# A change to a kernel

A Trainium2 kernel in raw Bass. Each change is traced through the code before it is run; then its result is given, and at the end why.

## The inputs

From the reference program:

~~~python
kernel_name = 'mk_conv_attn_hybrid_d2_conv_nchw512_r4_dbc99f'
~~~

The reference program's inputs, by name, type and shape:

~~~text
x: float32 [16, 128, 28, 28]
L0_conv_dw_w: float32 [128, 1, 3, 3]
L0_conv_dw_b: float32 [128]
L0_conv_bn1_g: float32 [128]
L0_conv_bn1_b: float32 [128]
L0_conv_bn1_m: float32 [128]
L0_conv_bn1_v: float32 [128]
L0_conv_pw_w: float32 [128, 128, 1, 1]
L0_conv_pw_b: float32 [128]
L0_conv_bn2_g: float32 [128]
L0_conv_bn2_b: float32 [128]
L0_conv_bn2_m: float32 [128]
L0_conv_bn2_v: float32 [128]
L1_attn_Wq: float32 [128, 128]
L1_attn_Wk: float32 [128, 128]
L1_attn_Wv: float32 [128, 128]
L1_ffn_Wr: float32 [128, 8]
L1_ffn_W1: float32 [8, 128, 512]
L1_ffn_b1: float32 [8, 512]
L1_ffn_W2: float32 [8, 512, 128]
L1_ffn_b2: float32 [8, 128]
~~~

## The kernel

This version passes the check below. Parts that the changes do not touch are left out, as marked.

~~~python
from contextlib import ExitStack
import concourse.bass as bass
from concourse import mybir
F32 = mybir.dt.float32
F16 = mybir.dt.float16
BF16 = mybir.dt.bfloat16
I32 = mybir.dt.int32
U32 = mybir.dt.uint32
ALU = mybir.AluOpType
ACT = mybir.ActivationFunctionType
AX = mybir.AxisListType
P = 128
IMAGES, SIDE = 16, 28
L = SIDE * SIDE
HALF = L // 2
TOKENS = IMAGES * L
TT, NT = 112, 7
PAD = SIDE + 2
TAPS = 9
PARTS, GROUP_CHANNELS = 4, 32
PLANE = PAD * PAD
EPS = 1e-5
GROUP = 4
DW_THRESH, PW_THRESH = 4.0, 0.001
Q_THRESH, K_THRESH, V_THRESH = 0.25, 0.25, 0.3
E, HID = 8, 512
FC = HID // P
WSCALE = 64.0
TILE = 256
REGION = TOKENS + TILE
TILES = (2 * TOKENS + E * (TILE - 1)) // TILE
# ... lines 32 to 36 left out
BANK = 512
DEEP = 4
# ... lines 39 to 45 left out
SUM_DEEP, SUM_AHEAD = 4, 2
# ... lines 47 to 56 left out
WEIGHTS_FROM, WEIGHTS_TO = 1, E + 1
CHANNEL_PARAMETERS = ("dw_b", "pw_b", "bn1_g", "bn1_b", "bn1_m", "bn1_v", "bn2_g", "bn2_b", "bn2_m", "bn2_v")
GN = 2 * NT
LOGITS = NT * P
# ... lines 61 to 64 left out
DVE_STEPS = {"x": 4, "norm": 7, "z": 16}
def build(nc, a, out):
# ... lines 67 to 72 left out
    with ExitStack() as ctx:
# ... lines 74 to 77 left out
        psum = [ctx.enter_context(nc.psum_tensor(f"pair_{n}", [P, 2 * BANK], F32)) for n in "abcd"]
        pa, pb, pc, pd = psum
        ident = sb("ident", [P, P], F32)
        ident16 = sb("ident16", [P, P], F16)
        group_avg = sb("group_avg", [P, P], F32)
        before = sb("before", [P, P], BF16)
# ... lines 84 to 94 left out
        avg_all = sb("avg_all", [P, P], F32)
# ... lines 96 to 112 left out
        gs = sb("gs", [P, 32], F32)
# ... lines 114 to 131 left out
        sq = part(L // 2).bitcast(BF16)
        sk = part(L // 2).bitcast(BF16)
        sv = part(NT * P // 2)[0:TT, :].bitcast(BF16)
        seen_g = sb("seen_g", [P, NT * (L + TT)], BF16)
        seen = seen_g[0:TT, :]
        t2 = part(2 * L).rearrange("p (u l) -> p u l", u=2)
        t2_all = sb("t2_all", [P, IMAGES * L], F32)
        staged = t2_all[:, IMAGES * L - 2 * E * HID:IMAGES * L].rearrange("p (n e h) -> p n e h", n=2, e=E)
# ... lines 140 to 182 left out
        S = {n: sem(n) for n in (
            "w_loaded", "pool_const", "w_turned", "w_copied", "consts_ready", "bn_var", "bn_root",
            "dve_taps", "taps_ready", "dve_set", "b2_split", "b2_moved",
            "x_loaded_0", "x_loaded_1", "again_0", "again_1", "gstat_ready", "gmean_ready", "gvar_ready", "xn_ready", "xhi_ready", "xlo_ready", "plane_out", "stacked_0", "stacked_1", "tile_gate", "plane_gate", "conv_ready",
            "h1_ready", "pwm_ready", "pw_ready", "h2_ready", "x1_ready",
            "stats1_ready", "stats2_ready", "var_ready", "root_ready", "norm_ready",
# ... lines 189 to 204 left out
        PAIRS = IMAGES // 2
        def some(value):
            return not (isinstance(value, int) and value <= 0)
        class Step:
            def __init__(self, k, j, u, held=False):
                self.k, self.j, self.u, self.held = k, j, u, held
            def image(self, d):
                if isinstance(self.k, int) and not 0 <= self.k - d < IMAGES:
                    return None
                if isinstance(self.k, int) and self.held != (d == 4 and self.k - d >= HELD):
                    return None
                return self.k - d, self.j + (self.u - d) // 2, (self.u - d) % 2
            def normed(self):
                return self.image(0) or self.image(2) or self.image(4)
        def held_step(i):
            return Step(i + 4, (i + 4) // 2, i % 2, held=True)
        def steps(eng, body, end=STEPS):
# ... lines 222 to 226 left out
            for k in range(LOOP_TO, end):
                body(Step(k, k // 2, k % 2))
        def with_weights(step):
            return isinstance(step.k, int) and WEIGHTS_FROM <= step.k < WEIGHTS_TO
        def table(engine, entries, t, count, most):
            if isinstance(t, int):
                count = min(count, TILES - t)
            return nc.values_load_multi_w_load_instructions(
                entries[0:1, bass.ds(t, count)], engines=[engine], min_val=0, max_val=most,
                skip_runtime_bounds_check_because="VectorE has bounded every entry of the tables")[1]
        def batch_of(t):
# ... lines 238 to 243 stand in the diff
            with nc.allow_non_contiguous_dma(reason="small parameters"):
                for n, name in enumerate(("L1_attn_Wq", "L1_attn_Wk", "L1_attn_Wv")):
                    sp.dma_start(w_raw[:, n, :], a[name]).then_inc(S["w_loaded"], 16)
# ... lines 247 to 257 left out
            for e in range(E):
                sp.dma_start(staged[:, 0, e, :], a["L1_ffn_W1"][e]).then_inc(S["stage_loaded"], 16)
                sp.dma_start(staged[:, 1, e, :].rearrange("p (f d) -> p f d", f=FC),
                             a["L1_ffn_W2"][e].rearrange("(f p) d -> p f d", p=P)).then_inc(S["stage_loaded"], 16)
            sp.wait_ge(S["pad_ready"], 3)
            spare = TILES - LEAST_TILES + 1
# ... lines 264 to 266 left out
            def gate(name, value):
                sp.wait_ge(S[name], value)
                sp.sem_inc(S["plane_gate"], 1)
            def stack_planes(i, j, u):
                if some(64 * j):
                    gate(f"stacked_{u}", 64 * j)
                if some(i - 1):
                    gate("conv_ready", i - 1)
                gate("xhi_ready", i + 1)
                gate("xlo_ready", i + 1)
# ... lines 277 to 281 left out
            def body(step):
                j = step.j
                if with_weights(step):
                    n = step.k - WEIGHTS_FROM
                    sp.wait_ge(S["w_mean"], n + 1)
                    sp.dma_start(staged[P - 1:P, 0, n, :], a["L1_ffn_b1"][n:n + 1]).then_inc(S["b1_loaded"], 16)
                    if n == E - 1:
                        sp.wait_ge(S["w_lo_ready"], 2 * E)
                if step.image(3):
                    i, _, u = step.image(3)
                    sp.wait_ge(S["t2_ready"], i + 1)
                    sp.dma_start(t2_all[:, bass.ds(i * L, L)], t2[:, u, :]).then_inc(S[f"t2_kept_{u}"], 16)
# ... lines 294 to 350 left out
            sp.wait_ge(S["h_ready"], 2 * TILES)
# ... lines 352 to 358 left out
        def _(pool):
# ... lines 360 to 406 left out
            def gate(name, value):
                pool.wait_ge(S[name], value)
                pool.sem_inc(S["gates"], 1)
            rows_end = pool.to_reg(XROWS - 1)
            table_end = pool.to_reg(2 * TOKENS - 1)
            def body(step):
                if step.image(0):
                    i, _, u = step.image(0)
                    gate("xhi_ready", i + 1)
                    G.tensor_tensor(padx[:, 1, 1:1 + SIDE, 1:1 + SIDE], xn64[:, :].rearrange("p (h w) -> p h w", w=SIDE),
                                    padx[:, 0, 1:1 + SIDE, 1:1 + SIDE], ALU.subtract).then_inc(S["xlo_ready"], 1)
                if not step.image(4):
                    return
                i, j, u = step.image(4)
                pool.wait_ge(S["hi_ready"], i + 1)
                G.tensor_tensor(rows[:, u, :, P:2 * P], xf[:, :, :], rows[:, u, :, 0:P], ALU.subtract).then_inc(S["lo_ready"], 1)
# ... lines 423 to 425 left out
            def rows_whole(i):
                gate("lo_ready", i + 1)
                gate("rows_ready", i + 1)
            def send_rows(u, t):
                for k in range(2):
                    pool.indirect_dma_start(
                        xs, bass.IndirectOffsetOnAxis(ap=pos[:, u, t, k:k + 1].bitcast(U32), axis=0),
                        rows[:, u, t, :].bitcast(U32), None, bounds_check=rows_end, oob_is_err=False).then_inc(S[f"sent_{u}"], 16)
# ... lines 434 to 441 stand in the diff
                        y[:, t % STORE_DEEP, s, :], None, bounds_check=table_end, oob_is_err=False).then_inc(S[f"stored_{place}"], 16)
            for t in range(TILES):
                for i in range(HELD, IMAGES):
# ... lines 445 to 451 left out
        def _(pe):
            T = nc.tensor
            pe.wait_ge(S["pool_const"], POOL_CONSTS)
            pe.wait_ge(S["w_loaded"], 16 * W_LOADS)
            for n in range(4):
                last = T.transpose(pa[:, n * P:(n + 1) * P], w_raw[:, n, :], ident[:])
            last.then_inc(S["w_turned"], 1)
# ... lines 459 to 478 stand in the diff
                    ky, kx = tap // 3, tap % 3
                    for h in range(2):
                        for g in range(PARTS):
                            last = T.matmul(pa[g * GROUP_CHANNELS:(g + 1) * GROUP_CHANNELS, h * BANK:h * BANK + HALF], tap_w[:, g, tap, :],
                                            stacked_rows[:, u, g, ky + 14 * h:ky + 14 * h + 14, kx:kx + SIDE],
                                            start=(tap == 0), stop=(tap == TAPS - 1), tile_position=(0, g * GROUP_CHANNELS))
                if end == TAPS:
                    last.then_inc(S["conv_ready"], 1)
            def pointwise(i):
                pe.wait_ge(S["pwm_ready"], i + 1)
                pe.wait_ge(S["h1_ready"], i + 1)
# ... lines 490 to 500 stand in the diff
                last.then_inc(S["t1_ready"], 1)
            def turn_xn(i):
                pe.wait_ge(S["xn1_ready"], i + 1)
                for t in range(NT):
                    last = T.transpose(pb[:, t * P:t * P + TT], xn[:, t, :], ident[0:TT, 0:TT])
                last.then_inc(S["xnt_ready"], 1)
            def project(i, w, ready):
# ... lines 508 to 520 stand in the diff
                pe.wait_ge(S["sq_ready"], i + 1)
                project(i, 1, "k_ready")
            def values(i):
# ... lines 524 to 553 stand in the diff
                        l0 = max(t * TT, h * HALF)
                        last = T.matmul(pc[:, h * BANK + l0 - h * HALF:h * BANK + HALF], sv[:, t * P:(t + 1) * P],
# ... lines 556 to 568 stand in the diff
            def rank(i, pair):
                pe.wait_ge(S["xn2_ready"], i + 1)
                pe.wait_ge(S["chosen_ready"], i + 1)
                T.matmul(pair[:, 0:(NT + 1) * E], before[0:TT, :], chosen[:, :], start=True, stop=False)
                for t in range(NT):
                    n_after = NT - t
                    last = T.matmul(pair[:, (t + 1) * E:(NT + 1) * E].rearrange("p (t e) -> p t e", e=E), ones[0:TT, :],
                                    chosen[:, t * E:(t + 1) * E].rearrange("p (k e) -> p k e", k=1).broadcast_to([TT, n_after, E]),
                                    start=False, stop=(t == NT - 1))
# ... lines 578 to 623 stand in the diff
                pe.wait_ge(S["rank_read"], i)
                pe.wait_ge(S["xn2_ready"], i)
                pe.wait_ge(S["t2_ready"], i + 1)
                for t in range(NT):
                    T.transpose(pa[0:TT, t * P:(t + 1) * P], t2[:, i % 2, t * TT:(t + 1) * TT], ident[:])
                for t in range(NT):
                    last = T.matmul(pa[0:TT, LOGITS + t * E:LOGITS + (t + 1) * E], t2[:, i % 2, t * TT:(t + 1) * TT], wr_c[:], start=True, stop=True)
                last.then_inc(S["t2t_ready"], 1)
# ... lines 632 to 634 left out
            pe.wait_ge(S["rank_read"], HELD)
            def hidden(t):
                w0 = experts[t] * HID
                hp, slot = (pb, pc)[t % 2], t % DEEP
                if some(2 * (t - 1)):
                    pe.wait_ge(S["g_ready"], 2 * (t - 1))
                pe.wait_ge(S[f"xrt_loaded_{slot}"], 16 * (t // DEEP) + 16)
                for f in range(FC):
                    for m, (wp, xp) in enumerate(((0, 0), (0, 1), (1, 0))):
                        last = T.matmul(hp[:, f * TILE:(f + 1) * TILE], w1[:, wp, bass.ds(w0 + f * P, P)],
                                        xrt[:, slot, xp, :], start=(m == 0), stop=(m == 2))
                    if f % GELU_HALF == GELU_HALF - 1:
                        last.then_inc(S["h_ready"], 1)
            def output(t):
                w0, c0 = experts[t] * HID, experts[t] * P
                if some(t - 1):
                    pe.wait_ge(S["y_copied"], t - 1)
                pe.wait_ge(S["ghl_ready"], 2 * t + 2)
                for s in range(2):
                    b0 = (t % 2) * BANK + s * P
                    dst = pd[:, b0:b0 + P]
                    T.matmul(dst, two_rows[:], b2[:, bass.ds(c0, P)], start=True, stop=False)
                    for f in range(FC):
                        for m, (wp, gp) in enumerate(((0, 0), (1, 0), (0, 1))):
                            last = T.matmul(dst, ghl[:, t % 2, gp, f * TILE + s * P:f * TILE + (s + 1) * P],
                                            w2[:, wp, bass.ds(w0 + f * P, P)], start=False, stop=(f == FC - 1 and m == 2))
                last.then_inc(S["y_ready"], 1)
# ... lines 662 to 668 left out
            pe.wait_ge(S["t2_ready"], IMAGES)
            hidden(1)
            for t in range(TILES):
                for i in range(HELD, IMAGES):
                    if t == HELD_AT[i - HELD]:
                        held_t2(i)
                    if t == HELD_AT[i - HELD] + 8:
                        rank(i, pa)
                if t + 2 < TILES:
                    hidden(t + 2)
                if (t + 3) % TAKE == 0 and t + 3 < TILES:
                    take_experts(t + 3, min(TAKE, TILES - t - 3))
                output(t)
            def turn_sum(i):
                if some(i + 1 - SUM_DEEP):
                    pe.wait_ge(S["o_ready"], i + 1 - SUM_DEEP)
                pe.wait_ge(S["ysum_ready"], i + 1)
                for t in range(NT):
                    last = T.transpose(psum[i % SUM_DEEP][:, t * P:t * P + TT], ysum[:, i % SUM_DEEP, t, :], ident[0:TT, 0:TT])
                last.then_inc(S["yt_ready"], 1)
            for i in range(IMAGES):
                turn_sum(i)
        @block.scalar
        def _(act):
            A = nc.scalar
# ... lines 694 to 697 left out
            act.wait_ge(S["bn_var"], 1)
            A.activation(bn[:, :, 1], bn[:, :, 0], ACT.Sqrt).then_inc(S["bn_root"], 1)
# ... lines 700 to 709 stand in the diff
                A.activation(padx[:, 0, 1:1 + SIDE, 1:1 + SIDE], xn64[:, :].rearrange("p (h w) -> p h w", w=SIDE),
                             ACT.Identity).then_inc(S["xhi_ready"], 1)
            def first_relu(i):
                if some(i):
                    act.wait_ge(S["pw_ready"], i)
                act.wait_ge(S["conv_ready"], i + 1)
                A.activation(h1[:, :].rearrange("p (h c) -> p h c", h=2), halves(pa), ACT.Relu,
                             scale=bn[:, 0, 2:3], bias=bn[:, 0, 7:8]).then_inc(S["h1_ready"], 1)
            def second_relu(i):
                if some(i):
                    act.wait_ge(S["x1_ready"], i)
                act.wait_ge(S["pw_ready"], i + 1)
                A.activation(h2[:, :].rearrange("p (h c) -> p h c", h=2), halves(pa), ACT.Relu,
                             scale=bn[:, 1, 6:7], bias=bn[:, 1, 7:8]).then_inc(S["h2_ready"], 1)
            def norm_rows(out_, pair, n0, ts, done, width=P):
                for t in ts:
                    last = A.activation(out_[:, t, 0:width], pair[0:TT, t * P:t * P + width], ACT.Identity,
                                        scale=rstd[0:TT, n0 + t:n0 + t + 1], bias=shift[0:TT, n0 + t:n0 + t + 1])
                if NT - 1 in ts:
                    last.then_inc(S[done], 1)
            def copy_xt(i):
                if some(i):
                    act.wait_ge(S["v_ready"], i)
# ... lines 733 to 745 stand in the diff
                act.wait_ge(S["xn2_ready"], i + 1)
                A.activation(rows[:, u, :, 0:P], xf[:, :, :], ACT.Identity).then_inc(S["hi_ready"], 1)
            def high_weights(j):
                act.wait_ge(S["w_centred"], j + 1)
                act.wait_ge(S["b1_loaded"], 16 * j + 16)
                A.activation(w1[:, 0, bass.ds(j * HID, HID)], staged[:, 0, j, :], ACT.Copy, scale=WSCALE).then_inc(S["w_hi_ready"], 1)
                A.activation(w2[:, 0, bass.ds(j * HID, HID)], staged[:, 1, j, :], ACT.Copy, scale=WSCALE).then_inc(S["w_hi_ready"], 1)
            def deviations(step):
                act.wait_ge(S["var_ready"], step.k + 1)
                A.activation(root[:, :], var[:, :], ACT.Sqrt).then_inc(S["root_ready"], 1)
# ... lines 756 to 775 stand in the diff
                    if some(moe[0]):
# ... lines 777 to 782 stand in the diff
            act.wait_ge(S["tables_early"], 1)
            def half_of(tensor, t, h):
                return tensor[:, t % 2, GELU_HALF * h:GELU_HALF * (h + 1), :].rearrange("p f k -> p (f k)")
            def gelu(t):
                hp = (pb, pc)[t % 2]
                if some(2 * (t - 1)):
                    act.wait_ge(S["ghl_ready"], 2 * (t - 1))
                for h in range(2):
                    act.wait_ge(S["h_ready"], 2 * t + h + 1)
                    A.activation(half_of(g, t, h), hp[:, h * BANK:(h + 1) * BANK], ACT.Gelu, scale=1.0 / WSCALE).then_inc(S["g_ready"], 1)
            def high_half(t):
                if some(t - 1):
                    act.wait_ge(S["y_ready"], t - 1)
                for h in range(2):
                    act.wait_ge(S["g_ready"], 2 * t + h + 1)
                    A.activation(ghl[:, t % 2, 0, h * 2 * TILE:(h + 1) * 2 * TILE], half_of(g, t, h), ACT.Copy).then_inc(S["g_hi_ready"], 1)
            def gate_tanh(q, half):
                act.wait_ge(S["arg_ready"], q + 1)
                A.activation(tanh[:, half, :, :], arg[:, half, :, :], ACT.Tanh).then_inc(S["tanh_ready"], 1)
# ... lines 802 to 806 left out
            for t in range(TILES):
                for i in range(HELD, IMAGES):
# ... lines 809 to 827 left out
            for u in range(SUM_DEEP):
                act.wait_ge(S[f"out_{u}"], 16 * IMAGES // SUM_DEEP)
        @block.vector
        def _(dve):
# ... lines 832 to 854 left out
            V.tensor_scalar(bn[:, :, 0], chan_bn[:, :, 3], EPS, None, ALU.add).then_inc(S["bn_var"], 1)
# ... lines 856 to 863 left out
            V.tensor_copy(w_t[:, :, :].rearrange("p n c -> p (n c)"), pa[:, 0:4 * P]).then_inc(S["w_copied"], 1)
            V.tensor_tensor(wr_c[:, :], wr[:, :], pc[:, 0:E], ALU.subtract).then_inc(S["w_copied"], 1)
            V.tensor_scalar(bn[:, 0, 2:3], bn[:, 0, 6:7], 1.0 / (WSCALE * WSCALE), None, ALU.mult).then_inc(S["consts_ready"], 1)
            def make_taps():
# ... lines 868 to 872 left out
                link(V.tensor_tensor(dw64[half:P, :, :], dw64[half:P, :, :], dw16[half:P, :, :], ALU.subtract))
                V.tensor_tensor(tap_w[:, :, :, :].rearrange("p g t c -> p (g t) c"), bc_mid(same[:, :], PARTS * TAPS),
                                bc_last(dw64[:, :, :].rearrange("p g t -> p (g t)"), GROUP_CHANNELS), ALU.mult).then_inc(S["taps_ready"], 1)
            def group_sums(part, image):
                if not image:
                    return
                i, j, u = image
# ... lines 880 to 883 left out
                elif part == 1:
                    V.bn_stats(gst[:, 6:12], xb[:, u, HALF:L]).then_inc(S["dve_w"], 1)
                elif part == 2:
                    dve.wait_ge(S["dve_w"], 3 * i + 1)
                    V.tensor_tensor(gs[:, 0:4], stats[:, 1], stats[:, 1], ALU.mult).then_inc(S["dve_w"], 1)
                elif part == 3:
                    V.tensor_reduce(gs[:, 8:9], stats[:, 1], AX.X, ALU.add)
                elif part == 4:
                    dve.wait_ge(S["dve_w"], 3 * i + 2)
                    V.tensor_reduce(gs[:, 4:5], gs[:, 0:4], AX.X, ALU.add)
                elif part == 5:
                    V.tensor_reduce(gs[:, 5:6], stats[:, 2], AX.X, ALU.add).then_inc(S["dve_w"], 1)
                elif part == 6:
                    dve.wait_ge(S["dve_w"], 3 * i + 3)
                    V.scalar_tensor_tensor(out=gs[:, 9:10], in0=gs[:, 4:5], scalar=float(L // 4), in1=gs[:, 5:6],
# ... lines 899 to 907 stand in the diff
                for t in range(NT):
                    last = V.bn_stats(st[:, 6 * (n0 + t):6 * (n0 + t) + 6], pair[0:TT, t * P:(t + 1) * P])
                last.then_inc(S[done], 1)
            def variances(link, step):
                if step.image(2):
                    dve.wait_ge(S["stats1_ready"], step.image(2)[0] + 1)
                if step.image(4):
                    dve.wait_ge(S["stats2_ready"], step.image(4)[0] + 1)
                stats = st[:, :].rearrange("p (t k) -> p k t", k=6)
                V.tensor_tensor(ln[:, 0, :], stats[:, 1], stats[:, 4], ALU.add)
                V.tensor_tensor(ln[:, 2, :], stats[:, 2], stats[:, 5], ALU.add)
                link(V.tensor_tensor(ln[:, 1, :], stats[:, 1], stats[:, 4], ALU.subtract))
                link(V.tensor_tensor(ln[:, 3, :], ln[:, 1, :], ln[:, 1, :], ALU.mult))
                link(V.scalar_tensor_tensor(out=ln[:, 4, :], in0=ln[:, 3, :], scalar=P / 4.0, in1=ln[:, 2, :], op0=ALU.mult, op1=ALU.add))
                V.tensor_scalar(var[0:TT, 0:GN], ln[:, 4, :], 1.0 / P, EPS, ALU.mult, ALU.add).then_inc(S["var_ready"], 1)
            def scales(link, step, pair):
# ... lines 924 to 926 left out
                if step.image(0):
                    V.tensor_scalar(gs[:, 22:23], rstd[:, GN:GN + 1], WSCALE, None, ALU.mult)
                    V.scalar_tensor_tensor(out=shift[:, GN:GN + 1], in0=gs[:, 16:17], scalar=WSCALE, in1=rstd[:, GN:GN + 1],
                                           op0=ALU.mult, op1=ALU.mult)
                if step.image(4):
                    last_channel = pair[0:TT, 0:NT * P].rearrange("p (t c) -> p c t", c=P)[:, P - 1, :]
# ... lines 933 to 936 left out
            def mask_weights(i):
# ... lines 938 to 943 left out
                V.tensor_scalar(pw_masked[:], w_t[:, 3, :], gs[:, 25:26], None, ALU.mult).then_inc(S["pwm_ready"], 1)
            def add_block(i, j, u):
                link = Chain("dve_x", DVE_STEPS["x"] * i + 2)
                dve.wait_ge(S["h2_ready"], i + 1)
                link(V.tensor_reduce(gs[:, 26:27], h2[:, :], AX.X, ALU.max))
                link(V.tensor_scalar(gs[:, 27:28], gs[:, 26:27], PW_THRESH, None, ALU.is_ge))
                assert link.n + 2 == DVE_STEPS["x"], link.n
                dve.wait_ge(S[f"again_{u}"], 16 * j + 16)
                V.scalar_tensor_tensor(out=x1[:, u, :], in0=h2[:, :], scalar=gs[:, 27:28], in1=x1[:, u, :],
                                       op0=ALU.mult, op1=ALU.add).then_inc(S["x1_ready"], 1)
            def spikes(out_, in_, i, threshold, ready, done):
                dve.wait_ge(S[ready], i + 1)
                V.tensor_scalar(out_, in_, threshold, None, ALU.is_ge).then_inc(S[done], 1)
            def hide_later(i):
                if some(NT * i + NT):
                    dve.wait_ge(S["seen_ready"], NT * i + NT)
                diag = seen.rearrange("p (t k) -> p t k", k=L + TT)[:, :, 0:TT]
                V.tensor_tensor(diag, diag, bc_mid(causal[0:TT, :], NT), ALU.mult).then_inc(S["tri_ready"], 1)
            def add_attention(i, j, u):
                if some(16 * j):
                    dve.wait_ge(S[f"t2_kept_{u}"], 16 * j)
                dve.wait_ge(S["att_ready"], i + 1)
                dve.wait_ge(S["x1_ready"], i + 1)
                V.tensor_tensor(t2[:, u, :].rearrange("p (t h q) -> p h q t", t=NT, h=2),
                                pc[:, :].rearrange("p (h c) -> p h c", h=2)[:, :, 0:HALF].rearrange("p h (q t) -> p h q t", t=NT),
                                x1[:, u, :].rearrange("p (h q t) -> p h q t", h=2, t=NT), ALU.add).then_inc(S["t2_ready"], 1)
            def rt3(k):
                return rt[:, k, :].rearrange("p (t e) -> p t e", e=E)
            def pick(link, values, best, out_mask, parts, image):
                link(V.tensor_reduce(rs[:, best, :], rt3(values), AX.X, ALU.max), parts[0], image)
                link(V.tensor_tensor(rt3(1), rt3(values), bc_last(rs[:, best, :], E), ALU.is_equal), parts[1], image)
                link(V.tensor_tensor(rt3(2), rt3(1), bc_mid(descend[0:TT, :], NT), ALU.mult), parts[2], image)
                link(V.tensor_reduce(rs[:, 3, :], rt3(2), AX.X, ALU.max), parts[3], image)
# ... lines 977 to 988 stand in the diff
                if some(16 * 2 * NT * j):
                    dve.wait_ge(S[f"sent_{u}"], 16 * 2 * NT * j)
                fields = rows[:, u, :, 2 * P:ROW].bitcast(F32)
                V.tensor_scalar(fields[:, :, 0], token[:, :], 2.0, None, ALU.mult)
                V.tensor_scalar(fields[:, :, 1], rs[:, 3, :], -1.0, float(E), ALU.mult, ALU.add)
                V.tensor_tensor(fields[:, :, 2], rs[:, 2, :], rs[:, 0, :], ALU.subtract)
                link(V.tensor_scalar(token[:, :], token[:, :], float(L), None, ALU.add))
                return link
            def place(link, i, u, pair):
                dve.wait_ge(S["rank_ready"], i + 1)
                link(V.tensor_tensor(rt3(7), pair[0:TT, 0:NT * E].rearrange("p (t e) -> p t e", e=E), bc_mid(base[0:TT, :], NT), ALU.add))
                V.tensor_tensor(base[:, :], base[:, :], pair[:, NT * E:(NT + 1) * E], ALU.add).then_inc(S["rank_read"], 1)
                dve.wait_ge(S["rank_read"], i + 1)
# ... lines 1002 to 1004 left out
                link(V.tensor_reduce(rs[:, 11, :], rt3(9), AX.X, ALU.add))
                V.tensor_copy(pos[:, u, :, :].rearrange("p t k -> p k t"), rs[:, 10:12, :]).then_inc(S["rows_ready"], 1)
# ... lines 1007 to 1013 stand in the diff
                    V.scalar_tensor_tensor(out=w[:, 1, bass.ds(j * HID, HID)], in0=staged[:, stage, j, :], scalar=WSCALE,
                                           in1=w[:, 0, bass.ds(j * HID, HID)], op0=ALU.mult, op1=ALU.subtract).then_inc(S["w_lo_ready"], 1)
            def body(step):
# ... lines 1017 to 1058 stand in the diff
                    split_b2()
                if isinstance(step.k, int) and step.k == EARLY_IMAGES + 3:
                    keep_early()
                if isinstance(step.k, int) and step.k == EARLY_IMAGES + 4:
# ... lines 1063 to 1076 left out
            def tile_rows(link, skips, t0, count, first, runs):
# ... lines 1078 to 1082 left out
                V.tensor_scalar(tile_row[:, t0:t0 + count], tcol[:, 1, 0:count], first, None, ALU.add)
# ... lines 1084 to 1126 left out
            def split_b2():
                V.tensor_scalar(b2_tmp[:, 0, :], b2_raw[:, :], WSCALE, None, ALU.mult).then_inc(S["b2_split"], 1)
                dve.wait_ge(S["b2_split"], 1)
                V.scalar_tensor_tensor(out=b2_tmp[:, 1, :], in0=b2_raw[:, :], scalar=WSCALE, in1=b2_tmp[:, 0, :],
                                       op0=ALU.mult, op1=ALU.subtract).then_inc(S["b2_split"], 1)
# ... lines 1132 to 1134 left out
            def fields(q, half):
                f = fld[:, half, :, :, :]
                first = q * DEEP
# ... lines 1138 to 1145 left out
                V.scalar_tensor_tensor(out=arg[:, half, 0:count, :], in0=mine[:, half, 0:count, :], scalar=0.5, in1=f[:, :, :, 2],
                                       op0=ALU.subtract, op1=ALU.mult).then_inc(S["arg_ready"], 1)
                V.tensor_tensor(dest[:, place, 0:count, :], mine[:, half, 0:count, :], f[:, :, :, 0], ALU.add).then_inc(S["dest_ready"], 1)
            def split(t):
                for h in range(2):
                    dve.wait_ge(S["g_hi_ready"], 2 * t + h + 1)
                    V.tensor_tensor(ghl[:, t % 2, 1, h * 2 * TILE:(h + 1) * 2 * TILE], gv(t, h),
                                    ghl[:, t % 2, 0, h * 2 * TILE:(h + 1) * 2 * TILE], ALU.subtract).then_inc(S["ghl_ready"], 1)
            def gv(t, h):
                return g[:, t % 2, 2 * h:2 * h + 2, :].rearrange("p f k -> p (f k)")
            def gate(q, half):
                dve.wait_ge(S["tanh_ready"], q + 1)
                V.tensor_scalar(share[:, half, :, :], tanh[:, half, :, :], 0.5 / WSCALE, 0.5 / WSCALE, ALU.mult, ALU.add).then_inc(S["gate_ready"], 1)
            def gated(t):
# ... lines 1160 to 1163 left out
                b0 = (t % 2) * BANK
                V.tensor_tensor(y[:, t % STORE_DEEP, :, :], pd[:, b0:b0 + 2 * P].rearrange("p (s c) -> p s c", s=2),
                                bc_last(share[:, half, slot, :], P), ALU.mult).then_inc(S["y_copied"], 1)
            fields(0, 0)
            split(0)
            gate(0, 0)
            split(1)
            for t in range(TILES):
                for i in range(HELD, IMAGES):
                    at, step = HELD_AT[i - HELD], held_step(i)
                    norm_link = Chain("dve_norm", DVE_STEPS["norm"] * (i + 4))
                    if t == at + 1:
                        dve.wait_ge(S["t2t_ready"], i + 1)
                        token_stats(pa, NT, "stats2_ready")
                        take_logits(i, pa)
                        variances(norm_link, step)
                    if t == at + 3:
# ... lines 1181 to 1187 stand in the diff
                        V.tensor_tensor(rows[:, i % 2, :, P:2 * P], xf[:, :, :], rows[:, i % 2, :, 0:P], ALU.subtract).then_inc(S["lo_ready"], 1)
                if LATE_TABLES_AT <= t < LATE_TABLES_AT + LATE_PARTS:
                    late_tables(t - LATE_TABLES_AT)
                gated(t)
                if t % DEEP == 2 and t + 2 < TILES:
                    q, half = batch_of(t + 2)
                    fields(q, half)
                if t + 2 < TILES:
                    split(t + 2)
                if t % DEEP == DEEP - 1 and t + 1 < TILES:
                    q, half = batch_of(t + 1)
                    gate(q, half)
            def sum_rows(i):
                if some(i + 1 - SUM_DEEP):
# ... lines 1202 to 1204 left out
            def add_rows(i):
                dve.wait_ge(S["yt_ready"], i + 1)
                if some(16 * (i // SUM_DEEP)):
                    dve.wait_ge(S[f"out_{i % SUM_DEEP}"], 16 * (i // SUM_DEEP))
                V.tensor_tensor(o[:, i % SUM_DEEP, :].rearrange("p (q t) -> p t q", t=NT), psum[i % SUM_DEEP][:, 0:NT * P].rearrange("p (t k) -> p t k", k=P)[:, :, 0:TT],
                                t2_all[:, i * L:(i + 1) * L].rearrange("p (t k) -> p t k", k=TT), ALU.add).then_inc(S["o_ready"], 1)
# ... lines 1211 to 1214 left out
            for i in range(IMAGES):
                if i + SUM_AHEAD < IMAGES:
# ... lines 1217 to 1236 left out
~~~

## The check

Each version is built for the chip and then run in the instruction-level simulator with its race detector on. The run must end, and the outputs must be finite and agree with the reference within bounds. A version can fail by a data race, a semaphore race, a deadlock, NaN or inf, wrong values, a read of memory that it has not written, or a refusal by the build. The simulator fills memory that was never written with NaN and refuses most reads of bytes that still belong to an earlier tile.

## Change 1, to the kernel above

~~~diff
--- before.py
+++ after.py
@@ -238,6 +238,8 @@
             return t // DEEP, t // DEEP % 2
         def store_uses(b, tiles=TILES):
             return sum(1 for t in range(tiles) if t // DEEP % STORE_BATCHES == b)
+        def score_pair(t):
+            return pa if t == 2 else pc
         @block.sync
         def _(sp):
             sp.dma_start(xb[:, 0, :], x_img[0]).then_inc(S["x_loaded_0"], 16)
@@ -434,8 +436,7 @@
             steps(pool, body)
             def store_tile(t):
                 place, slot = t // DEEP % STORE_BATCHES, t % DEEP
-                if t % 2 == 0:
-                    gate("y_copied", min(t + 2, TILES))
+                gate("y_copied", t + 1)
                 for s in range(2):
                     pool.indirect_dma_start(
                         ys, bass.IndirectOffsetOnAxis(ap=dest[:, place, slot, s:s + 1].bitcast(U32), axis=0),
@@ -459,20 +460,26 @@
             T.matmul(pc[:, 0:E], avg_all[:], wr[:], start=True, stop=True).then_inc(S["w_turned"], 1)
             pe.wait_ge(S["w_copied"], 2)
             def group_mean(i):
-                if some(i - 2):
-                    pe.wait_ge(S["sk_ready"], i - 2)
+                if some(i - 1):
+                    pe.wait_ge(S["h2_ready"], i - 1)
                 pe.wait_ge(S["gstat_ready"], i + 1)
-                T.matmul(pc[:, 0:2], group_avg[:], gs[:, 8:10], start=True, stop=True).then_inc(S["gmean_ready"], 1)
+                T.matmul(pa[:, 0:2], group_avg[:], gs[:, 8:10], start=True, stop=True).then_inc(S["gmean_ready"], 1)
             def weight_mean(n):
                 pe.wait_ge(S["stage_loaded"], 32 * E)
-                T.matmul(pc[:, BANK:2 * BANK], avg_all[:], staged[:, 0, n, :], start=True, stop=True).then_inc(S["w_mean"], 1)
+                if some(n - 1):
+                    pe.wait_ge(S["sv_ready"], n - 1)
+                T.matmul(pb[:, 0:BANK], avg_all[:], staged[:, 0, n, :], start=True, stop=True).then_inc(S["w_mean"], 1)
             def gate(name, value):
                 pe.wait_ge(S[name], value)
                 pe.sem_inc(S["tile_gate"], 1)
-            def conv(i, j, u, first, end):
+            def conv(step, i, j, u, first, end):
                 if first == 0:
                     if some(i):
                         gate("h2_ready", i)
+                    if step.image(0):
+                        gate("gvar_ready", i + 2)
+                    if step.image(3):
+                        gate("seen_ready", NT * (i - 2) + 3)
                     gate("taps_ready", 1)
                     gate(f"stacked_{u}", 64 * j + 64)
                 for tap in range(first, end):
@@ -490,11 +497,11 @@
                 for h in range(2):
                     last = T.matmul(pa[:, h * BANK:h * BANK + HALF], pw_masked[:], h1[:, h * HALF:(h + 1) * HALF], start=True, stop=True)
                 last.then_inc(S["pw_ready"], 1)
-            def turn_x1(i, u):
-                if some(NT * i - 1):
-                    pe.wait_ge(S["seen_ready"], NT * i - 1)
+            def turn_x1(step, i, u):
+                if with_weights(step):
+                    pe.wait_ge(S["w_centred"], step.k - WEIGHTS_FROM + 1)
                 if some(i):
-                    pe.wait_ge(S["xt_ready"], i)
+                    pe.wait_ge(S["sv_ready"], i)
                 pe.wait_ge(S["x1_ready"], i + 1)
                 for t in range(NT):
                     last = T.transpose(pb[0:TT, t * P:(t + 1) * P], x1[:, u, t * TT:(t + 1) * TT], ident[:])
@@ -508,13 +515,9 @@
                 for c0, c1 in ((0, BANK), (BANK, L)):
                     last = T.matmul(pc[:, c0:c1], w_t[:, w, :], xt[:, c0:c1], start=True, stop=True)
                 last.then_inc(S[ready], 1)
-            def queries(step, i):
+            def queries(i):
                 if some(i):
                     pe.wait_ge(S["t2_ready"], i)
-                if step.image(0):
-                    pe.wait_ge(S["gvar_ready"], i + 3)
-                if with_weights(step):
-                    pe.wait_ge(S["w_centred"], step.k - WEIGHTS_FROM + 1)
                 pe.wait_ge(S["xt_ready"], i + 1)
                 project(i, 0, "q_ready")
             def keys(i):
@@ -524,30 +527,26 @@
                 for t in range(NT):
                     last = T.matmul(pb[0:TT, t * P:(t + 1) * P], xt[:, t * TT:(t + 1) * TT], w_t[:, 2, :], start=True, stop=True)
                 last.then_inc(S["v_ready"], 1)
-            def scores(i, ts):
+            def scores(step, i, ts):
                 for t in ts:
                     width = L - t * TT
                     if t == 0:
                         pe.wait_ge(S["sk_ready"], i + 1)
-                        if some(i - 1):
-                            pe.wait_ge(S["rank_read"], i - 1)
-                    if t == 1:
-                        pe.wait_ge(S["sv_ready"], i + 1)
-                    if t >= 2:
-                        pe.wait_ge(S["seen_ready"], i * NT + t - 1)
-                    pair = (pd, pb)[t % 2]
+                    if t == 2:
+                        pe.wait_ge(S["h2_ready"], min(i + 2, IMAGES) if isinstance(i, int) else i + 2)
+                        if step.image(0):
+                            pe.wait_ge(S["gvar_ready"], i + 4)
+                    if t in (1, 3):
+                        pe.wait_ge(S["seen_ready"], i * NT + (t + 1) // 2)
+                    if t >= 4:
+                        pe.wait_ge(S["seen_ready"], i * NT + t)
                     for c0 in range(0, width, BANK):
                         c1 = min(c0 + BANK, width)
-                        last = T.matmul(pair[0:TT, c0:c1], sk[:, t * TT:(t + 1) * TT], sq[:, t * TT + c0:t * TT + c1], start=True, stop=True)
+                        last = T.matmul(score_pair(t)[0:TT, c0:c1], sk[:, t * TT:(t + 1) * TT], sq[:, t * TT + c0:t * TT + c1], start=True, stop=True)
                     last.then_inc(S["score_ready"], 1)
-            def attend(step, i):
+            def attend(i):
                 pe.wait_ge(S["tri_ready"], i + 1)
                 pe.wait_ge(S["sv_ready"], i + 1)
-                pe.wait_ge(S["sk_ready"], i + 1)
-                if step.image(0):
-                    pe.wait_ge(S["gvar_ready"], i + 4)
-                if with_weights(step):
-                    pe.wait_ge(S["w_centred"], step.k - WEIGHTS_FROM + 1)
                 for h in range(2):
                     tiles = [t for t in range(NT) if t * TT < (h + 1) * HALF]
                     for t in tiles:
@@ -556,13 +555,12 @@
                                         seen[:, t * L + l0:t * L + (h + 1) * HALF], start=(t == 0), stop=(t == tiles[-1]))
                 last.then_inc(S["att_ready"], 1)
             def turn_t2(i, u):
-                scored = min(i + 2, IMAGES) if isinstance(i, int) else i + 2
-                pe.wait_ge(S["seen_ready"], NT * scored)
                 if some(i):
                     pe.wait_ge(S["rank_read"], i)
                 pe.wait_ge(S["t2_ready"], i + 1)
                 for t in range(NT):
                     T.transpose(pd[0:TT, t * P:(t + 1) * P], t2[:, u, t * TT:(t + 1) * TT], ident[:])
+            def logits(u):
                 for t in range(NT):
                     last = T.matmul(pd[0:TT, LOGITS + t * E:LOGITS + (t + 1) * E], t2[:, u, t * TT:(t + 1) * TT], wr_c[:], start=True, stop=True)
                 last.then_inc(S["t2t_ready"], 1)
@@ -578,46 +576,50 @@
                 last.then_inc(S["rank_ready"], 1)
             def body(step):
                 norm, cnv, add, att, moe = (step.image(d) for d in range(5))
+                if with_weights(step):
+                    weight_mean(step.k - WEIGHTS_FROM)
+                if moe:
+                    turn_t2(moe[0], moe[2])
+                if att:
+                    scores(step, att[0], (0,))
                 if norm:
                     group_mean(norm[0])
-                if with_weights(step):
-                    weight_mean(step.k - WEIGHTS_FROM)
+                if moe:
+                    logits(moe[2])
                 if att:
-                    scores(att[0], (0, 1, 2))
+                    scores(step, att[0], (1,))
+                if add:
+                    turn_x1(step, add[0], add[2])
+                if att:
+                    scores(step, att[0], (2, 3))
                 if cnv:
-                    conv(*cnv, 0, 1)
+                    conv(step, *cnv, 0, 1)
                 if att:
-                    scores(att[0], (3,))
+                    scores(step, att[0], (4,))
                 if cnv:
-                    conv(*cnv, 1, 2)
+                    conv(step, *cnv, 1, 4)
                 if att:
-                    scores(att[0], (4,))
+                    scores(step, att[0], (5,))
                 if cnv:
-                    conv(*cnv, 2, 3)
+                    conv(step, *cnv, 4, 5)
                 if att:
-                    scores(att[0], (5, 6))
-                if add:
-                    turn_x1(add[0], add[2])
-                if moe:
-                    turn_t2(moe[0], moe[2])
+                    scores(step, att[0], (6,))
                 if cnv:
-                    conv(*cnv, 3, 4)
+                    conv(step, *cnv, 5, 7)
                 if att:
-                    attend(step, att[0])
-                if cnv:
-                    conv(*cnv, 4, 7)
+                    attend(att[0])
                 if add:
                     turn_xn(add[0])
                 if cnv:
-                    conv(*cnv, 7, 9)
+                    conv(step, *cnv, 7, 9)
                 if add:
-                    queries(step, add[0])
+                    queries(add[0])
                     values(add[0])
                     keys(add[0])
+                if moe:
+                    rank(moe[0], pd)
                 if cnv:
                     pointwise(cnv[0])
-                if moe:
-                    rank(moe[0], pd)
             steps(pe, body)
             def held_t2(i):
                 pe.wait_ge(S["h2_ready"], IMAGES)
@@ -700,10 +702,11 @@
             def halves(pair):
                 return pair[:, :].rearrange("p (h c) -> p h c", h=2)[:, :, 0:HALF]
             act.wait_ge(S["consts_ready"], 1)
-            def group_norm(i, u):
+            def normalise(i, u):
                 if some(i):
                     act.wait_ge(S["xlo_ready"], i)
                 A.activation(xn64[:, :], xb[:, u, :], ACT.Identity, scale=gs[:, 22:23], bias=shift[:, GN:GN + 1]).then_inc(S["xn_ready"], 1)
+            def high_plane(i):
                 if some(16 * i):
                     act.wait_ge(S["plane_out"], 16 * i)
                 act.wait_ge(S["xn_ready"], i + 1)
@@ -733,13 +736,13 @@
                 act.wait_ge(S["xnt_ready"], i + 1)
                 A.activation(xt[:, :].rearrange("p (t k) -> p t k", k=TT), pb[:, 0:NT * P].rearrange("p (t k) -> p t k", k=P)[:, :, 0:TT],
                              ACT.Copy).then_inc(S["xt_ready"], 1)
-            def see(i):
-                for t in range(NT):
+            def see(i, ts):
+                for t in ts:
                     if t == 0:
                         if some(i):
                             act.wait_ge(S["att_ready"], i)
                     act.wait_ge(S["score_ready"], i * NT + t + 1)
-                    A.activation(seen[:, t * L + t * TT:(t + 1) * L], (pd, pb)[t % 2][0:TT, 0:L - t * TT], ACT.Sign).then_inc(S["seen_ready"], 1)
+                    A.activation(seen[:, t * L + t * TT:(t + 1) * L], score_pair(t)[0:TT, 0:L - t * TT], ACT.Sign).then_inc(S["seen_ready"], 1)
             def high_rows(i, j, u):
                 if some(16 * 2 * NT * j):
                     act.wait_ge(S[f"sent_{u}"], 16 * 2 * NT * j)
@@ -756,20 +759,23 @@
             def body(step):
                 norm, cnv, add, att, moe = (step.image(d) for d in range(5))
                 if att:
-                    see(att[0])
-                if with_weights(step):
-                    high_weights(step.k - WEIGHTS_FROM)
+                    see(att[0], range(5))
                 if step.normed():
                     deviations(step)
+                if att:
+                    see(att[0], (5, 6))
+                if step.normed():
                     act.wait_ge(S["norm_ready"], step.k + 1)
                 if add:
                     if some(add[0]):
                         act.wait_ge(S["xnt_ready"], add[0])
                     norm_rows(xn, pb, 0, range(NT), "xn1_ready")
                 if norm:
-                    group_norm(norm[0], norm[2])
+                    normalise(norm[0], norm[2])
                 if add:
                     copy_xt(add[0])
+                if norm:
+                    high_plane(norm[0])
                 if cnv:
                     first_relu(cnv[0])
                 if moe:
@@ -777,6 +783,8 @@
                         act.wait_ge(S["lo_ready"], moe[0])
                     norm_rows(xf, pd, NT, range(NT), "xn2_ready", P - 1)
                     high_rows(*moe)
+                if with_weights(step):
+                    high_weights(step.k - WEIGHTS_FROM)
                 if cnv:
                     second_relu(cnv[0])
             steps(act, body)
@@ -899,9 +907,9 @@
                                            op0=ALU.mult, op1=ALU.add).then_inc(S["gstat_ready"], 1)
             def group_variance(i):
                 dve.wait_ge(S["gmean_ready"], i + 1)
-                V.tensor_scalar(gs[:, 14:15], pc[:, 0:1], 0.25, None, ALU.mult)
-                V.tensor_scalar(gs[:, 15:16], pc[:, 1:2], 1.0 / L, EPS, ALU.mult, ALU.add)
-                V.tensor_scalar(gs[:, 16:17], pc[:, 0:1], -0.25, None, ALU.mult).then_inc(S["gvar_ready"], 1)
+                V.tensor_scalar(gs[:, 14:15], pa[:, 0:1], 0.25, None, ALU.mult)
+                V.tensor_scalar(gs[:, 15:16], pa[:, 1:2], 1.0 / L, EPS, ALU.mult, ALU.add)
+                V.tensor_scalar(gs[:, 16:17], pa[:, 0:1], -0.25, None, ALU.mult).then_inc(S["gvar_ready"], 1)
                 dve.wait_ge(S["gvar_ready"], i + 1)
                 V.scalar_tensor_tensor(out=var[:, GN:GN + 1], in0=gs[:, 14:15], scalar=gs[:, 16:17], in1=gs[:, 15:16], op0=ALU.mult, op1=ALU.add)
             def token_stats(pair, n0, done):
@@ -977,12 +985,14 @@
                 link(V.tensor_tensor(rt3(out_mask), rt3(2), bc_last(rs[:, 3, :], E), ALU.is_equal), parts[4], image)
             def take_logits(i, pair):
                 V.tensor_copy(rt[:, 10, :], pair[0:TT, LOGITS:LOGITS + NT * E]).then_inc(S["logit_read"], 1)
-            def route(i, j, u, following):
+            def route(i, j, u, following, att):
                 link = Chain("dve_z", DVE_STEPS["z"] * i)
                 dve.wait_ge(S["logit_read"], i + 1)
                 dve.wait_ge(S["norm_ready"], i + 5)
                 link(V.tensor_tensor(rt3(0), rt3(10), bc_last(rstd[0:TT, NT:2 * NT], E), ALU.mult), 0, following)
                 pick(link, 0, 0, 4, (1, 2, 3, 4, 5), following)
+                if att:
+                    add_attention(*att)
                 link(V.scalar_tensor_tensor(out=rt[:, 5, :], in0=rt[:, 4, :], scalar=-3.0e38, in1=rt[:, 0, :], op0=ALU.mult, op1=ALU.add), 6, following)
                 pick(link, 5, 2, 6, (None,) * 5, None)
                 V.tensor_tensor(chosen[:, 0:NT * E], rt[:, 4, :], rt[:, 6, :], ALU.add).then_inc(S["chosen_ready"], 1)
@@ -1007,7 +1017,7 @@
                 assert link.n == DVE_STEPS["z"], link.n
             def centre_weights(j):
                 dve.wait_ge(S["w_mean"], j + 1)
-                V.tensor_tensor(staged[0:P - 1, 0, j, :], staged[0:P - 1, 0, j, :], pc[0:P - 1, BANK:2 * BANK], ALU.subtract).then_inc(S["w_centred"], 1)
+                V.tensor_tensor(staged[0:P - 1, 0, j, :], staged[0:P - 1, 0, j, :], pb[0:P - 1, 0:BANK], ALU.subtract).then_inc(S["w_centred"], 1)
             def low_weights(j):
                 dve.wait_ge(S["w_hi_ready"], 2 * j + 2)
                 for w, stage in ((w1, 0), (w2, 1)):
@@ -1017,42 +1027,45 @@
                 norm, cnv, add, att, moe = (step.image(d) for d in range(5))
                 following = step.image(-1) if not isinstance(step.k, int) or step.k + 1 < IMAGES else None
                 norm_link = Chain("dve_norm", DVE_STEPS["norm"] * step.k)
+                if with_weights(step):
+                    centre_weights(step.k - WEIGHTS_FROM)
                 if norm:
                     group_variance(norm[0])
-                if with_weights(step):
-                    centre_weights(step.k - WEIGHTS_FROM)
-                if att:
-                    hide_later(att[0])
+                if moe:
+                    dve.wait_ge(S["t2t_ready"], moe[0] + 1)
+                    token_stats(pd, NT, "stats2_ready")
                 if add:
                     dve.wait_ge(S["t1_ready"], add[0] + 1)
                     token_stats(pb, 0, "stats1_ready")
+                if step.normed():
+                    variances(norm_link, step)
                 if moe:
-                    dve.wait_ge(S["t2t_ready"], moe[0] + 1)
-                    token_stats(pd, NT, "stats2_ready")
                     take_logits(moe[0], pd)
                 if step.normed():
-                    variances(norm_link, step)
                     scales(norm_link, step, pd)
-                if att:
-                    add_attention(*att)
-                if with_weights(step):
-                    low_weights(step.k - WEIGHTS_FROM)
                 if isinstance(step.k, int) and step.k == 0:
                     make_taps()
+                if att:
+                    hide_later(att[0])
                 if moe:
-                    z_link = route(*moe, following)
+                    z_link = route(*moe, following, att)
                 else:
                     for part in range(SUM_PARTS):
                         group_sums(part, following)
+                    if att:
+                        add_attention(*att)
                 if add:
                     spikes(sq[:, :], pc[:, 0:L], add[0], Q_THRESH, "q_ready", "sq_ready")
                 if cnv:
                     mask_weights(cnv[0])
                 if add:
                     spikes(sv[:, :], pb[0:TT, 0:NT * P], add[0], V_THRESH, "v_ready", "sv_ready")
-                    spikes(sk[:, :], pc[:, 0:L], add[0], K_THRESH, "k_ready", "sk_ready")
                 if moe:
                     place(z_link, moe[0], moe[2], pd)
+                if add:
+                    spikes(sk[:, :], pc[:, 0:L], add[0], K_THRESH, "k_ready", "sk_ready")
+                if with_weights(step):
+                    low_weights(step.k - WEIGHTS_FROM)
                 if cnv:
                     add_block(*cnv)
                 if isinstance(step.k, int) and step.k == 2:
@@ -1181,7 +1194,7 @@
                         norm_link.n = DVE_STEPS["norm"] - 4
                         scales(norm_link, step, pa)
                     if t == at + 4:
-                        z_link = route(i, i // 2, i % 2, None)
+                        z_link = route(i, i // 2, i % 2, None, None)
                     if t == at + 9:
                         place(z_link, i, i % 2, pa)
                         dve.wait_ge(S["hi_ready"], i + 1)
~~~

### Trace

1. Hunks in order.
   - `score_pair`: tile 2 uses `pa`, the others `pc`.
   - `store_tile`: gates on `y_copied` `t + 1` for every tile.
   - `group_mean` moves from `pc` to `pa[:, 0:2]`; `weight_mean` moves to `pb[:, 0:BANK]`; `conv` gains two gates.
   - `turn_x1`, `queries`, `scores`, `attend`, `turn_t2`: waits are exchanged, and `logits` is split off.
   - The PE body is reordered.
   - ACT: `group_norm` is split; `see` is split; `high_weights` moves late.
   - DVE: `group_variance` reads `pa`; `centre_weights` reads `pb`; `add_attention` goes inside `route`; `hide_later`, `low_weights` and the sk spikes move.
   Below, step k has norm k, cnv k-1, add k-2, att k-3, moe k-4.

2. `store_tile`. Tile t stores `y[:, t % STORE_DEEP]`, written by `gated(t)`, whose completion makes `y_copied` t+1. For t=0 the value is 1, and for the last tile TILES. Each tile now waits for exactly its own copy. Closed.

3. `pa` at the start of step k. Could `group_mean` overwrite live data? It waits `h2_ready` k-1, so image k-2 (the cnv of step k-1) has been read by `second_relu`. At k=1 there is no such wait. The only earlier content is `group_mean(0)`, and `gstat_ready` 2 comes from `group_sums` after `group_variance(0)` on DVE, which itself waited `gvar_ready` 1. Set-up content is released by `w_copied` 2. Closed.

4. `scores` t=2 in `pa`. `h2_ready` `min(i + 2, IMAGES)` with i=k-3 is k-1, so image k-2 is out. `gvar_ready` i+4 = k+1 means the mean of image k was read. At k=18, i=15 gives min 16, which is reachable. Width 784-224=560 fits two banks, split at 512. Closed.

5. `conv` after that. Gates: `gvar_ready` (k-1)+2 = k+1, and `seen_ready` 7*(k-3)+3, which is the Sign of tile 2. At k=3 that is 3, at k=10 it is 52. At k=1,2 there is no att, and at k=16 there is no norm, so the matching gate drops with its writer. `pa` is clean for tap 0.

6. `pc`. Tile 0 waits `sk_ready` i+1, so the previous keys were read. Tile 1 waits seen 7i+1, tile 3 waits 7i+2 (tiles 0,1), tiles 4, 5, 6 wait 7i+4, +5, +6. Each is the read of the former `pc` tile. `attend` waits `tri_ready`, and `hide_later` waited `seen_ready` 7i+7, so tile 6 was read. `queries` waits `t2_ready` k-2, which is the att image's `add_attention`. `keys` waits `sq_ready`. The removed `gvar_ready` and `w_centred` waits guarded data that no longer lies in `pc`. Closed.

7. `pb`. `weight_mean(n)` at step n+1 waits `sv_ready` n-1, where values of image n-2 were the last user. `turn_x1` waits `w_centred` k and `sv_ready` a. Is n=1 open? `some(n - 1)` is false, there is no `turn_x1` at step 1, and `centre_weights(0)` may still read `pb`. On PE, `conv` of step 1 gates `gvar_ready` 2. On DVE `centre_weights(0)` precedes `group_variance(1)`, whose third instruction raises it. The Trainium skill, on PSUM, states that the VectorE queue is strict FIFO, and its VectorE page says the next operation starts only when the pipe has emptied, so that read is over. For n=2 the wait is `sv_ready` 1, by values(0) in step 2. Closed by the gate.

8. `values` writes `pb` with no wait of its own, but `queries` has just waited `xt_ready`, which is the copy out of `pb`. Closed.

9. `pd`. Scores left it. `turn_t2` waits `rank_read` m, so `place` has read the old ranks; the earlier DVE reads (logits, stats, last channel) precede it and `xn2_ready` was waited by `rank`. `t2t_ready` is raised by the last logits matmul, after the transposes on the same queue; the TensorE page states matmuls complete in program order. `rank` at columns 0:64 waits `xn2_ready` and `chosen_ready`. Closed.

10. Cycle within a step? PE: t2 turn, score 0, group mean, logits, score 1, `turn_x1`, scores 2 and 3, conv 0, score 4, conv, scores 5 and 6, `attend`. ACT sees 0-4, then `deviations` on `var_ready`. That needs DVE's `t2t_ready` and `t1_ready`, which PE issues before score 2. `scales` needs `root_ready`, given before tiles 5,6; ACT then sees 5,6 before waiting `norm_ready`. `hide_later` runs after `scales` and needs all seven. `attend` follows, then `add_attention` inside `route`, then `turn_xn` and `queries`. `copy_xt` needs `xnt_ready`, and nothing there needs `high_plane`. No cycle.

11. Tail. PE: queries, values, keys, rank, pointwise. DVE: sq, mask, sv, place, sk, low weights, `add_block`. `keys` needs sq only; `rank` needs xn2 and chosen; `place` needs rank; `add_block` needs pointwise. `high_weights` sits before `second_relu` and needs `w_centred` and `b1_loaded`, neither of which waits on the tail. Closed.

12. SP at step 8 waits `w_lo_ready` 16, now met late in DVE's step. What does DVE need from SP's body(8) before that? `add_attention(5)` needs `t2_kept_1` 32, from steps 4 and 6. `add_block(7)` needs `again_1`, but stands after `low_weights`. `mask_weights` follows conv(7), so it needs stacking of image 7. SP's body waits `t2_ready` of its att image before the lines left out, and `attend` stands behind conv on PE, so stacking of the cnv image after that wait could never have run. It belongs to an earlier body. Closed.

13. `group_sums` of image k+1 now begins before `add_attention` in `route`. If SP loaded image k+1 in body(k) after its `t2_ready` wait, this would lock. The load lines are left out. `xb` has two halves, and half (k+1)%2 is free once image k-1 is normalised, in step k-1, so an earlier load is possible. The printed lines show no cycle.

14. `route(*moe, following, att)` has five arguments, and the held call gives `None, None`. When moe is absent (k=3, or held images) `add_attention` runs in the else branch, so it runs once per att image. It makes no `link` call, so the `dve_z` count holds.

15. After the steps: `held_t2` writes `pa`, and `attend(15)` already waited `tri_ready` 16, so tile 2 of image 15 was read. It also waited `sv_ready` 16, which frees `pb` for `hidden(0)`. `xn64` reuse waits `xlo_ready`, and the `xn_ready` wait stays in `high_plane`.

16. Weighing: the riskiest new access is `weight_mean(1)` over `pb`, closed by the `gvar_ready` gate in conv of step 1. What remains is the unseen placement of the image load (step 13), as a deadlock. No printed line fails, so the forecast is a pass.

Verdict before the run: it passes the check (chance of passing: 80 in 100).

### Result

The version failed with a semaphore race.

~~~text
SemaphoreRace: SP (I-125) increments semaphore 170:b1_loaded from 16 to 32 and is not ordered after Activation (I-17683)'s wait for it >= 16, which can be met by SP (I-110) (incremented it to 16) and also by this update: on hardware the wait may pass after either.
~~~

## Trying a fix

The message says that SP's increment of `b1_loaded` from 16 to 32 is not ordered after Activation's wait for 16, which SP's earlier increment to 16 meets. These are the loads for `n` = 1 and `n` = 0, and `high_weights(0)` waits for `16 * j + 16` = 16. The second load waits only for `w_mean` 2. Formerly `high_weights` preceded `deviations`, so `root_ready`, the DVE scales, `gstat_ready` and `group_mean` ordered `weight_mean(1)` behind that wait. Change 1 puts `high_weights` after `first_relu` and `weight_mean` before `group_mean`, so nothing in that chain covers the wait. A repair can order load `n` after the wait or after the earlier loads' increments. SP waiting for its own `16 * n` does the latter and keeps the new order. The other printed DMA waits show no such slip.

~~~diff
--- before.py
+++ after.py
@@ -287,4 +287,6 @@
                     n = step.k - WEIGHTS_FROM
                     sp.wait_ge(S["w_mean"], n + 1)
+                    if some(16 * n):
+                        sp.wait_ge(S["b1_loaded"], 16 * n)
                     sp.dma_start(staged[P - 1:P, 0, n, :], a["L1_ffn_b1"][n:n + 1]).then_inc(S["b1_loaded"], 16)
                     if n == E - 1:
~~~

Load `n` is now issued only after all `n` earlier loads have landed, so its increment follows every increment that Activation's wait for `16 * n` counts. The new wait needs nothing from another engine beyond loads that SP has already issued, so it adds no cycle, and the totals stay at 16 per load. The remaining risk is a second fault that the race hid, such as an ordering in left-out load lines or a later deadlock. Chance of passing: 77 in 100.

The patched version passed the check.

The run confirms that ordering each `b1_loaded` copy behind the earlier copies' increments ends the fault and that no second failure lay behind it; the patched version was not run on a chip. The patch cures the fault at its source and keeps the change whole. SP issues nothing further until the earlier copies have landed. Putting `weight_mean` back behind `group_mean`, whose `h2_ready` wait covers `high_weights(n - 1)`, looks like another cure, not run.

## Why change 1 failed

The rule is the race detector's: an increment that a `>=` wait did not count is safe if it is ordered after the wait, or after the increments that the wait counted. Before the change, `high_weights` also stood before `first_relu`, so the `h1_ready` wait in `pointwise(0)` protected the later copy too.

The Trainium skill's DMA page supports the rule: two DMAs in flight on one semaphore can fill a count before the first has landed. In the failing version no printed line keeps the first copy from still being in flight; a left-out line may.

The trace in hindsight. Step 11 met the place and closed it wrongly: "`high_weights` sits before `second_relu` and needs `w_centred` and `b1_loaded`, neither of which waits on the tail. Closed." That tests only whether the wait can be met. Following `b1_loaded` from SP back through `w_mean` to `weight_mean(1)`, then asking which PE wait proves `high_weights(0)` past its wait, would have shown none: `h1_ready` 1 is now too early, and `h2_ready` 1 is waited for in `group_mean(2)`, too late.

Step 16 then said that no printed line fails, which is false: the printed wait in `high_weights` and the printed copy in SP's body do.

Step 7 examined `weight_mean(1)` for its `pb` bytes alone and never for the semaphore that it releases. It also credited `sv_ready` 1 to `values(0)`; the DVE `spikes` call raises it after reading `pb`.

The `pb` closure in step 7 itself stands by the order of the VectorE queue, on which `group_variance` also relies when it waits for its third instruction alone. The statement that the next operation starts only when the pipe has emptied is too strong, because the page cited there adds that an operation that is not held starts earlier.

The lock raised in step 13 did not occur in the simulator: the patched version keeps that order in `route` and passed.

To carry over. When a block that waits on a semaphore moves later in its engine's order, or the trigger of that semaphore's next increment moves earlier, trace that increment back to its trigger. Find there a wait for a signal that is raised after the wait in question, or, for a `>=` wait, a wait for the increments that it counts. A signal now raised before that wait, as `h1_ready` here, no longer proves that the wait has passed.
